# A change to a kernel

A Trainium2 kernel in raw Bass. Each change is traced through the code before it is run; then its result is given, and at the end why.

## The inputs

From the reference program:

~~~python
kernel_name = 'mk_metaformer_d4_conv_nchw256_r4_2789e0'
~~~

The reference program's inputs, by name, type and shape:

~~~text
x: float32 [4, 64, 16, 16]
L0_conv_W: float32 [64, 64]
L0_conv_b: float32 [64]
L0_ffn_Wr: float32 [64, 8]
L0_ffn_br: float32 [8]
L0_ffn_W1: float32 [8, 64, 128]
L0_ffn_b1: float32 [8, 128]
L0_ffn_W2: float32 [8, 128, 64]
L0_ffn_b2: float32 [8, 64]
L0_ffn_gamma: float32 [64]
L0_ffn_beta: float32 [64]
L1_conv_w1: float32 [64, 64, 1, 1]
L1_conv_b1: float32 [64]
L1_conv_w3: float32 [64, 64, 3, 3]
L1_conv_b3: float32 [64]
L1_conv_w5: float32 [64, 64, 5, 5]
L1_conv_b5: float32 [64]
L1_conv_wq: float32 [32, 64, 1, 1]
L1_conv_bq: float32 [32]
L1_conv_wk: float32 [32, 64, 1, 1]
L1_conv_bk: float32 [32]
L1_conv_wv: float32 [64, 64, 1, 1]
L1_conv_bv: float32 [64]
L1_conv_sigma: float32 []
L1_conv_ca_w1: float32 [4, 64, 1, 1]
L1_conv_ca_w2: float32 [64, 4, 1, 1]
L1_conv_sa_w: float32 [1, 2, 7, 7]
L1_conv_tail_w: float32 [64, 128, 1, 1]
L1_conv_tail_b: float32 [64]
L1_ffn_Wg: float32 [64, 8]
L1_ffn_bg: float32 [8]
L1_ffn_W1: float32 [8, 64, 256]
L1_ffn_b1: float32 [8, 256]
L1_ffn_W2: float32 [8, 256, 64]
L1_ffn_b2: float32 [8, 64]
L2_conv_conv_w: float32 [64, 256]
L2_conv_gamma: float32 [64]
L2_conv_beta: float32 [64]
L2_ffn_gate_w: float32 [64, 8]
L2_ffn_gate_b: float32 [8]
L2_ffn_W1: float32 [8, 64, 128]
L2_ffn_b1: float32 [8, 128]
L2_ffn_W2: float32 [8, 128, 64]
L2_ffn_b2: float32 [8, 64]
L3_conv_Wk: float32 [64, 64]
L3_conv_bk: float32 [64]
L3_conv_Wq: float32 [64, 64]
L3_conv_bq: float32 [64]
L3_conv_Wv: float32 [64, 64]
L3_conv_bv: float32 [64]
L3_conv_Wr: float32 [64, 64]
L3_conv_br: float32 [64]
L3_conv_w_dw: float32 [64, 2]
L3_ffn_gate_w: float32 [64, 8]
L3_ffn_gate_b: float32 [8]
L3_ffn_W1: float32 [8, 64, 128]
L3_ffn_b1: float32 [8, 128]
L3_ffn_W2: float32 [8, 128, 64]
L3_ffn_b2: float32 [8, 64]
~~~

## The kernel

This version passes the check below. Parts that the changes do not touch are left out, as marked.

~~~python
import math
import numpy as np
import concourse.bass as bass
from concourse import mybir
from contextlib import ExitStack
BATCH, CH, SIDE = 4, 64, 16
PIX = SIDE * SIDE
HALVES, INNER = 2, BATCH // 2
PART = HALVES * CH
PART_SCALE = 1024.0
COLS = INNER * PIX
TILES = COLS // 128
EXPERTS, TOP_K = 8, 2
HIDDEN = [128, 256, 128, 128]
PAD_SIDE = SIDE + 4
TAPS = 25
LEVELS = 3
LN_EPS = [1e-6, 1e-5, 1e-5, 1e-6, 1e-5, 1e-6, 1e-5, 1e-6, 1e-5]
# ... lines 19 to 34 left out
        at, spans[pack] = 0, {}
# ... lines 36 to 40 left out
def metaformer(nc, a):
    F32, F16, BF16 = mybir.dt.float32, mybir.dt.float16, mybir.dt.bfloat16
    ALU, ACT, AX = mybir.AluOpType, mybir.ActivationFunctionType, mybir.AxisListType.X
    mm, tr = nc.tensor.matmul, nc.tensor.transpose
    act = nc.scalar.activation
    V, G = nc.vector, nc.gpsimd
    SPANS, WIDTHS = pack_plan()
    with ExitStack() as ctx:
        def sb(name, shape, dt=F32):
            return ctx.enter_context(nc.sbuf_tensor(name, shape, dt))
        def sem(name):
            return ctx.enter_context(nc.semaphore(name))
        both = [ctx.enter_context(nc.psum_tensor(f"banks{2 * i}{2 * i + 1}", [128, 1024], F32)) for i in range(2)]
        bank = [both[i // 2][:, (i % 2) * 512:(i % 2 + 1) * 512] for i in range(4)]
# ... lines 55 to 70 left out
        gauss = sb("gauss", [128, 2 * 2 * PIX])
        squares = sb("squares", [PART, COLS])
        rstd = sb("rstd", [PART, COLS])
        normed = 3 * [sb(f"normed{k}", [PART, COLS]) for k in range(3)]
        x = [x_in] + (3 * [sb(f"x{k}", [PART, COLS]) for k in range(3)])[:8]
        split_x = [sb(f"split_x{h}", [128, COLS], F16) for h in range(HALVES)]
        padded = [sb(f"padded{h}", [128, INNER * PAD_SIDE * PAD_SIDE], F16) for h in range(HALVES)]
        hidden = [sb(f"hidden{i}", [128, 2 * COLS]) for i in range(3)]
        idle_work = sb("idle_work", [128, 512], BF16)
        last_wide = sb("last_wide", [PART, COLS])
        rest = sb("rest", [PART, COLS])
        term = [sb(f"term{i}", [PART, COLS]) for i in range(3)]
        total = sb("total", [PART, COLS])
        def P(p, name):
            o, w = SPANS[p][name]
            return pack[p][:, o:o + w]
        def chunk(t, j):
            return t[:, j * PIX:(j + 1) * PIX]
        def tile(t, i):
# ... lines 90 to 104 stand in the diff
        S = {n: sem(n) for n in names}
        block = ctx.enter_context(nc.Block())
        @block.sync
        def _(sp):
            sp.dma_start(x_in[:, :], a["x"]).then_inc(S["x_loaded"], 16)
            sp.dma_start(pack["l0"][:, :], a["pack_l0"]).then_inc(S["l0_loaded"], 16)
            sp.dma_start(stage[0][:, :], a["w1_0"]).then_inc(S["w1_loaded0"], 16)
            sp.dma_start(w2[0][:, :], a["w2_0"]).then_inc(S["w2_loaded0"], 16)
# ... lines 113 to 117 left out
            sp.dma_start(toeplitz[:, :], a["toeplitz"]).then_inc(S["toeplitz_loaded"], 16)
            sp.dma_start(pack["l2"][:, :], a["pack_l2"]).then_inc(S["l2_loaded"], 16)
            sp.dma_start(gauss[:, :], a["gauss"]).then_inc(S["gauss_loaded"], 16)
# ... lines 121 to 123 left out
            sp.dma_start(pack["l3"][:, :], a["pack_l3"]).then_inc(S["l3_loaded"], 16)
# ... lines 125 to 132 left out
        ekey, query, qtok = mixer[0], mixer[1], mixer[2:6]
# ... lines 134 to 136 left out
        l0 = {n: sb(f"l0_{n}", [128, 32]) for n in "logit shifted prob scaled shifted2 prob2 shifted3 first second".split()}
        l0_small = {n: sb(f"l0s_{n}", [128, 8]) for n in "peak sum inv load scale peak2 sum2 inv2 peak3 behind tanh half".split()}
        l0_weight = sb("l0_weight", [128, INNER * EXPERTS])
        l0_b2s = sb("l0_b2s", [128, INNER])
# ... lines 141 to 144 left out
        rt = {n: sb(f"rt_{n}", [128, 64]) for n in "logit shifted exp eq r oh1 rest oh2 mask picked weight rem less inverse".split()}
        rs_ = {n: sb(f"rts_{n}", [128, 8]) for n in "peak at peak2 sum inv".split()}
        parts = sb("parts", [128, TILES * 128], F16)
# ... lines 148 to 157 left out
        ca_in = sb("ca_in", [8, 2])
        ca = sb("ca", [128, 4 * INNER])
        sa = sb("sa", [128, COLS])
        sa_feat = sb("sa_feat", [128, 16])
        inv_z = sb("inv_z", [128, 8])
        corner_w = sb("corner_w", [128, 4 * 128])
        corner_part = sb("corner_part", [128, 3 * 128])
        z_rows = sb("z_rows", [128, 128])
# ... lines 166 to 188 stand in the diff
        ROOTS, EXPS = "abs_reciprocal_sqrt_and_small", "exp_and_others"
        NE = EXPERTS
        def grid(ap):
            return ap.rearrange("p (y x) -> p y x", x=SIDE)
        pads = [padded[h][:, :].rearrange("p (b y x) -> p b y x", b=INNER, y=PAD_SIDE) for h in range(2)]
        def spread_to(ap, n):
            g = ap.shape[1]
            return ap.unsqueeze(2).broadcast_to([ap.shape[0], g, n])
        def repeat(ap, n):
            return ap.unsqueeze(1).broadcast_to([ap.shape[0], n, ap.shape[1]])
        def g8(ap):
            return ap.rearrange("p (g e) -> p g e", e=8)
        class Steps:
            def __init__(self, eng, name):
                self.eng, self.sem, self.n = eng, S[name], 0
            def mark(self, ins):
                ins.then_inc(self.sem, 1)
                self.n += 1
                return self.n
            def link(self, ins):
                self.mark(ins)
                self.eng.wait_ge(self.sem, self.n)
# ... lines 211 to 230 left out
        def _(pe):
            def busy(n, out):
                cols = out.shape[-1]
                for _ in range(n):
                    mm(out, idle_work[:, 0:128], idle_work[:, 0:cols], start=True, stop=True)
            def center(k, j, src, ready):
                ready(j)
                mm(bank[4 + j][:, 0:PIX], P("first", "center"), chunk(src, j), start=True, stop=True)\
                    .then_inc(S["ln_centered"], 1)
            def average(k, j):
                pe.wait_ge(S["ln_squared"], 2 * k + j + 1)
# ... lines 242 to 253 left out
            def experts(l, k):
                fc, base = fc_of[l], unit_base[l]
# ... lines 256 to 269 left out
                def up_straight(u, j):
                    e, f = divmod(u, fc)
                    at = e * HIDDEN[l] + f * 128
# ... lines 273 to 280 left out
                def up_split(u):
                    e, f = divmod(u, fc)
                    at = e * HIDDEN[l] + f * 128
# ... lines 284 to 296 left out
                def spread(e):
                    at, r = e // 2 * 128, slice(64 * (e % 2), 64 * (e % 2) + 32)
# ... lines 299 to 319 left out
                def down_scaled(e):
# ... lines 321 to 324 left out
                    for j in range(INNER):
                        for h in range(HALVES):
                            at, g = h * 512 + j * PIX, 2 * j + h
# ... lines 328 to 389 left out
            for j in range(INNER):
                pe.wait_ge(S["l0_xn"], j + 1)
                for h in range(HALVES):
                    for m in range(2):
                        at = j * PIX + m * 128
# ... lines 395 to 401 left out
                    last = mm(tile(bank[(4, 7)[j]], i), tile(normed[0], i), P("l0", "W"), start=True, stop=True)
                last.then_inc(S["l0_t"], 1)
            busy(2, bank[5][:, :])
            for j in range(INNER):
                pe.wait_ge(S["l0_t_rows"], j + 1)
                pe.wait_ge(S["l0_simsq"], 2 * j + 2)
                for m in range(2):
                    for h in range(HALVES):
                        at = (2 * j + m) * 128 + 64 * h
# ... lines 411 to 446 left out
                    last = mm(tile(bank[1], i), tile(O, i), P("l1", "wv"), start=True, stop=True)
                last.then_inc(S["v_rows_ps"], 1)
            def distances(j):
# ... lines 450 to 452 left out
                for h in range(HALVES):
                    for m in range(2):
                        at = j * PIX + m * 128
# ... lines 456 to 461 left out
                    last = tr(tile(gate_ps[j], m), tile(gated, 2 * j + m), P("l0", "identity"))
                last.then_inc(S["c_tok"], 1)
            def spatial_gates(j):
                pe.wait_ge(S["toeplitz_loaded"], 16)
                pe.wait_ge(S["sa_in"], 2 * j + 2)
                for c in range(2):
                    for n in range(2):
                        for h in range(HALVES):
                            at = 8 * j + 4 * c + 2 * n + h
# ... lines 471 to 474 left out
            def attend(j, rows_=range(4)):
                pe.wait_ge(S["v_rows"], j + 1)
                pe.wait_ge(S["attn"], 2 * j + 2)
                for r in rows_:
                    for m in range(2):
                        for h in range(HALVES):
                            i = 2 * j + h
                            at = i * 512 + m * PIX + r
# ... lines 483 to 488 left out
            def tail(j):
                pairs = [("tail0", "cbam_done", cbam), ("tail1", "nonlocal_in", nonlocal_)]
# ... lines 491 to 534 left out
            tail(1)
# ... lines 536 to 538 left out
            busy(NORM_TAIL[4], bank[0][:, :])
            experts(1, 4)
            for j in range(INNER):
                pe.wait_ge(S["x_ready"], x_count(4, j))
                mm(bank[4 + j][:, 0:PIX].rearrange("p (a y w) -> p a y w", a=2, w=SIDE), P("first", "center"),
                   chunk(x[4], j).rearrange("p (y a w) -> p a y w", a=2, w=SIDE), start=True, stop=True)\
                    .then_inc(S["ln_centered"], 1)
            averages(5)
            pe.wait_ge(S["l2_loaded"], 16)
            pe.wait_ge(S["corner_w"], 7)
            y_ps = (bank[0][:, 0:PIX], bank[2][:, 0:PIX])
            corners = normed[5][:, :].rearrange("p (a n b) -> p a b n", a=2, b=2)
            in_rows = normed[5][:, :].rearrange("p (a j y w) -> p j y a w", a=2, j=INNER, w=SIDE)
            by_row = lambda out: out.rearrange("p (y a w) -> p y a w", a=2, w=SIDE)
            pe.wait_ge(S["ln_out"], 2 * 5 + 1)
            mm(by_row(y_ps[0]), P("l2", "w0"), in_rows[:, 0], start=True, stop=False)
            pe.wait_ge(S["ln_out"], 2 * 5 + 2)
            for c in range(4):
                last = mm(bank[1][:, 0:128], corners[:, c // 2, c % 2], corner_w[:, c * 128:(c + 1) * 128],
                          start=c == 0, stop=c == 3)
            last.then_inc(S["z_ps"], 1)
            mm(by_row(y_ps[1]), P("l2", "w0"), in_rows[:, 1], start=True, stop=False)
            pe.wait_ge(S["z_rows"], 1)
            for j in range(INNER):
                r = slice(64 * j, 64 * j + 64)
                mm(y_ps[j], z_rows[r, :], P("l2", "up")[r, :], start=False, stop=True).then_inc(S["y_ps"], 1)
            busy(6, bank[3][:, :])
            pe.wait_ge(S["bn_stats"], 1)
            mm(bank[4][:, 0:2], P("l2", "pair_mean"), bn[:, 6:8], start=True, stop=True).then_inc(S["bn_ps"], 1)
            busy(11, bank[3][:, :])
            norm(6, x[5], x_ready(5))
            experts(2, 6)
# ... lines 571 to 647 stand in the diff
        def _(sc):
            sc.dma_start(pack["first"][:, :], a["pack_first"]).then_inc(S["first_loaded"], 16)
            nc.scalar.preload_act_table_set(ROOTS)
            st = Steps(sc, "act_chain")
            def square(k, j):
                sc.wait_ge(S["ln_centered"], 2 * k + j + 1)
                act(chunk(squares, j), bank[4 + j][:, 0:PIX], ACT.Square).then_inc(S["ln_squared"], 1)
            def inverse_deviation(k, j):
                sc.wait_ge(S["ln_variance"], 2 * k + j + 1)
                act(chunk(rstd, j), bank[6 + j][:, 0:PIX], ACT.Abs_reciprocal_sqrt,
                    bias=P("first", "eps6" if LN_EPS[k] == 1e-6 else "eps5")).then_inc(S["ln_rstd"], 1)
# ... lines 659 to 663 left out
            def split(k, l):
                sc.wait_ge(S["ln_out"], 2 * k + 1)
                act(chunk(split_x[0], 0)[0:64, :], chunk(normed[k], 0)[0:64, :], ACT.Copy).then_inc(S["split_act"], 1)
                nc.scalar.preload_act_table_set("gelu_and_others")
            def tanh_half(out, in_):
                return act(out, in_, ACT.Tanh, scale=0.5)
            def experts(l, between):
                fc, base = fc_of[l], unit_base[l]
                for u in range(NE * fc):
                    e, f = divmod(u, fc)
                    if u >= 3:
                        sc.wait_ge(S["moe_y"], base + u - 2)
                    sc.wait_ge(S["moe_hidden"], base + u + 1)
                    act(hidden[u % 3][:, :], both[u % 2][:, :], ACT.Gelu,
                        bias=P(f"l{l}", "e_b1")[:, e * fc + f:e * fc + f + 1]).then_inc(S["moe_gelu"], 1)
# ... lines 679 to 681 left out
                    if u and u % fc == 0 and e < (NE - 2 if l else L0_KEPT):
                        sc.wait_ge(S["moe_y"], base + u)
                        act(y_sb[e], bank[4 + e % 2][:, :], ACT.Identity, bias=P(f"l{l}", "e_b2")[:, e:e + 1])\
# ... lines 685 to 687 left out
                if l:
                    sc.wait_ge(S["moe_wide"], NE * l)
                    act(last_wide[:, :], bank[7][:, :], ACT.Copy).then_inc(S["last_wide"], 1)
                nc.scalar.preload_act_table_set(ROOTS)
            def route_exp(l):
                def step(u):
                    if u == 0:
                        sc.wait_ge(S["route_shift"], l)
                        tanh_half(rt["exp"][:, :], rt["shifted"][:, :]).then_inc(S["route_exp"], 1)
                return step
            sc.wait_ge(S["first_loaded"], 16)
            for j in range(INNER):
                square(0, j)
            for j in range(INNER):
                sc.wait_ge(S["l0_q"], j + 1)
# ... lines 703 to 706 left out
            for i in range(BATCH):
                sc.wait_ge(S["l0_sim"], i + 1)
                act(relu_sim[:, i * 512:(i + 1) * 512], bank[i][:, :], ACT.Relu).then_inc(S["l0_relu"], 1)
            sc.wait_ge(S["w1_loaded0"], 16)
            act(w1_hi[0][:, :], stage[0][:, :], ACT.Copy).then_inc(S["w1_split0"], 1)
            norm(1)
            split(1, 0)
            def image_routing(u):
# ... lines 715 to 719 left out
                elif u == 3:
                    sc.wait_ge(S["l0_exp_in"], 3)
                    tanh_half(l0_small["tanh"][:, 0:4], l0_small["behind"][:, 0:4]).then_inc(S["l0_exp"], 1)
                elif u == 5:
                    sc.wait_ge(S["l0_b2s"], 2)
                    for j in range(INNER):
                        act(chunk(term[0], j), chunk(normed[1], j), ACT.Identity, bias=l0_b2s[:, j:j + 1])\
                            .then_inc(S["l0_base"], 1)
# ... lines 728 to 732 left out
            for j in range(INNER):
                if j:
                    inverse_deviation(3, 1)
                sc.wait_ge(S["ln_out"], 2 * 3 + j + 1)
                for h in range(HALVES):
                    act(pads[h][64 * h:64 * h + 64, j, 2:2 + SIDE, 2:2 + SIDE],
                        grid(chunk(normed[3], j)[64 * h:64 * h + 64, :]), ACT.Copy).then_inc(S["v_hi"], 1)
            nc.scalar.preload_act_table_set(EXPS)
            sc.wait_ge(S["pool_setup"], SETUP)
            def similarities(j):
                sc.wait_ge(S["neg_scale"], 1)
                marks = []
                for i in (2 * j, 2 * j + 1):
                    sc.wait_ge(S["dist"], i + 1)
                    cut = slice(i * 512, (i + 1) * 512)
                    marks.append(st.mark(act(simil[:, cut], bank[4 + i][:, :], ACT.Exp, scale=neg_scale[:, 0:1])))
                for i in (2 * j, 2 * j + 1):
                    cut = slice(i * 512, (i + 1) * 512)
                    sc.wait_ge(st.sem, marks[i - 2 * j])
                    act(attn[:, cut], simil[:, cut], ACT.Exp, bias=P("first", "minus_one")).then_inc(S["attn"], 1)
            def gate_pixels(j):
                sc.wait_ge(S["sa_ps"], j + 1)
                tanh_half(chunk(sa, j), gate_ps[j][:, 0:PIX]).then_inc(S["sa_map"], 1)
            for j in range(INNER):
                sc.wait_ge(S["conv_done"], j + 1)
                act(chunk(O, j), conv_ps[j][:, 0:PIX], ACT.Identity, bias=conv_b[:, 0:1],
                    accum_out=stats[:, 2 * j:2 * j + 1]).then_inc(S["conv_out"], 1)
                sc.wait_ge(S["qk_done"], j + 1)
                act(chunk(QK, j), qk_ps[j][:, 0:PIX], ACT.Identity, bias=P("l1", "qk_b")).then_inc(S["qk_sb"], 1)
                sc.wait_ge(S["qk_sb"], j + 1)
                for h in range(HALVES):
# ... lines 764 to 767 left out
                    if h == 0:
                        sc.wait_ge(S["ca_s"], j + 1)
# ... lines 770 to 776 left out
            split(4, 1)
            experts(1, route_exp(1))
            norm(5)
            sc.wait_ge(S["bn_var"], 1)
            act(bn[:, 13:14], bn[:, 11:12], ACT.Abs_reciprocal_sqrt, bias=P("first", "eps5")).then_inc(S["bn_rstd"], 1)
            sc.wait_ge(S["bn_ab"], 2)
            act(chunk(bn_relu, 1), bank[2][:, 0:PIX], ACT.Relu, bias=bn[:, 16:17], scale=bn[:, 14:15])\
                .then_inc(S["bn_out"], 1)
            norm(6)
# ... lines 786 to 818 stand in the diff
            act(query[:, :], bank[1][:, :], ACT.Copy).then_inc(S["qc_sb"], 1)
            nc.scalar.preload_act_table_set(ROOTS)
            norm(8)
            split(8, 3)
            experts(3, route_exp(3))
        @block.vector
        def _(ve):
            st = Steps(ve, "dve_chain")
            TT, TS, STT = V.tensor_tensor, V.tensor_scalar, V.scalar_tensor_tensor
            def rmax(out, in_):
                return V.tensor_reduce(out, in_, AX, ALU.max)
            def rsum(out, in_):
                return V.tensor_reduce(out, in_, AX, ALU.add)
            def norm_chunk(k, j):
                ve.wait_ge(S["ln_rstd"], 2 * k + j + 1)
                TT(chunk(normed[k], j), bank[4 + j][:, 0:PIX], chunk(rstd, j), ALU.mult).then_inc(S["ln_out"], 1)
# ... lines 835 to 837 left out
            def split_low(k, l, j):
                for h in ((0, 1), (1, 0))[j]:
                    if (j, h) == (0, 0):
                        ve.wait_ge(S["split_act"], l + 1)
                    else:
                        ve.wait_ge(S["split_pool"], 3 * l + 1 + (j and 2 - h))
                    here, other = slice(64 * h, 64 * h + 64), slice(64 - 64 * h, 128 - 64 * h)
                    TT(chunk(split_x[h], j)[other, :], chunk(normed[k], j)[here, :], chunk(split_x[h], j)[here, :],
                       ALU.subtract).then_inc(S["split_lo"], 1)
            def first_at_peak(below, n, rank, out):
                c = lambda name: rt[name][:, 0:n]
                s = lambda name: rs_[name][:, 0:n // 8]
                st.link(STT(c("r"), below, 0.0, rank[:, 0:n], ALU.is_equal, ALU.mult))
                st.link(rmax(s("at"), g8(c("r"))))
                st.link(TT(g8(out), g8(c("r")), spread_to(s("at"), 8), ALU.is_equal))
            def without_first(values, n):
                st.link(STT(rt["rest"][:, 0:n], rt["oh1"][:, 0:n], -3e38, values, ALU.mult, ALU.add))
                st.link(rmax(rs_["peak2"][:, 0:n // 8], g8(rt["rest"][:, 0:n])))
            def exp_of(t, n):
                st.link(TS(rt["less"][:, 0:n], t, -1.0, 1.0, ALU.mult, ALU.add))
                st.link(V.reciprocal(rt["inverse"][:, 0:n], rt["less"][:, 0:n]))
                st.link(STT(t, t, 1.0, rt["inverse"][:, 0:n], ALU.add, ALU.mult))
# ... lines 860 to 899 left out
            def experts(l):
                base, k, terms = unit_base[l] + NE * fc_of[l], NE * (l - 1), (NE - 1) * l
# ... lines 902 to 950 left out
            def squared(i):
                ve.wait_ge(S["l0_relu"], i + 1)
                cut = slice(i * 512, (i + 1) * 512)
# ... lines 954 to 967 left out
            for j in range(INNER):
                ve.wait_ge(S["ln_rstd"], 2 * 1 + j + 1)
                STT(chunk(normed[1], j), bank[4 + j][:, 0:PIX], 1.0, chunk(rstd, j), ALU.mult, ALU.mult,
                    accum_out=usum[:, j:j + 1]).then_inc(S["ln_out"], 1)
# ... lines 972 to 1089 left out
            def token_features(j):
# ... lines 1091 to 1094 left out
                ve.wait_ge(st.sem, summed)
                TS(sa_feat[:, 8 * j:8 * j + 4], sa_feat[:, 8 * j:8 * j + 4], 1.0 / CH, None, ALU.mult)\
                    .then_inc(S["sa_in"], 1)
            def gate_both(j):
                ve.wait_ge(S["sa_map"], j + 1)
                STT(chunk(cbam, j), chunk(sa, j), 1.0, chunk(gated, j), ALU.add, ALU.mult).then_inc(S["cbam_done"], 1)
# ... lines 1101 to 1108 left out
            def add_input(j):
                ve.wait_ge(S["tail"], j + 1)
# ... lines 1111 to 1127 left out
            by_corner_row = normed[5][:, :].rearrange("p (a j n) -> p j a n", a=2, j=INNER)
            halves = lambda t: t.rearrange("p (a n) -> p a n", a=2)
            for j in range(INNER):
                ve.wait_ge(S["ln_rstd"], 2 * 5 + j + 1)
                TT(by_corner_row[:, j], halves(bank[4 + j][:, 0:PIX]), halves(chunk(rstd, j)), ALU.mult)\
                    .then_inc(S["ln_out"], 1)
            y_ps = (bank[0][:, 0:PIX], bank[2][:, 0:PIX])
            ve.wait_ge(S["z_ps"], 1)
            V.tensor_copy(z_rows[:, :], bank[1][:, 0:128]).then_inc(S["z_rows"], 1)
            for j in range(INNER):
                ve.wait_ge(S["y_ps"], j + 1)
                counted = st.mark(V.bn_stats(bn_parts[:, 6 * j:6 * j + 6], y_ps[j]))
            ve.wait_ge(st.sem, counted)
            V.bn_aggr(bn[:, 6:8], bn_parts[:, :]).then_inc(S["bn_stats"], 1)
            ve.wait_ge(S["bn_ps"], 1)
            ve.wait_ge(S["bn_stats"], 1)
            st.link(TT(bn[:, 10:11], bn[:, 6:7], bank[4][:, 0:1], ALU.subtract))
            STT(bn[:, 11:12], bn[:, 10:11], bn[:, 10:11], bank[4][:, 1:2], ALU.mult, ALU.add).then_inc(S["bn_var"], 1)
            st.link(TS(bn[:, 15:16], bank[4][:, 0:1], -1.0, None, ALU.mult))
            ve.wait_ge(S["l2_loaded"], 16)
            ve.wait_ge(S["bn_rstd"], 1)
            TT(bn[:, 14:15], bn[:, 13:14], P("l2", "gamma"), ALU.mult).then_inc(S["bn_ab"], 1)
            ve.wait_ge(S["bn_ab"], 1)
            STT(bn[:, 16:17], bn[:, 15:16], bn[:, 14:15], P("l2", "beta"), ALU.mult, ALU.add).then_inc(S["bn_ab"], 1)
            ve.wait_ge(S["bn_ab"], 2)
            st.link(TS(chunk(bn_relu, 0), y_ps[0], bn[:, 14:15], bn[:, 16:17], ALU.mult, ALU.add))
            STT(chunk(x[5], 0), chunk(bn_relu, 0), 0.0, chunk(x[4], 0), ALU.max, ALU.add).then_inc(S["x_ready"], 1)
            ve.wait_ge(S["bn_out"], 1)
            TT(chunk(x[5], 1), chunk(bn_relu, 1), chunk(x[4], 1), ALU.add).then_inc(S["x_ready"], 1)
            norm(6)
            route(6, 2)
# ... lines 1159 to 1216 stand in the diff
                st.mark(TT(g64(att_exp[:, j * 192:(j + 1) * 192]), g64(att_exp[:, j * 192:(j + 1) * 192]),
                           repeat(P("l3", "dw1_row"), 3), ALU.mult))
                st.link(V.reciprocal(att_inv[:, c], att_z[:, c]))
                mine = mix_sum[:, j * 64:(j + 1) * 64]
                for v in range(3):
# ... lines 1222 to 1234 stand in the diff
            experts(3)
        @block.gpsimd
        def _(po):
            po.dma_start(pack["l1"][:, :], a["pack_l1"]).then_inc(S["l1_loaded"], 16)
            po.dma_start(select[:, :], a["select"]).then_inc(S["small_loaded"], 16)
            po.dma_start(ident16[:, :], a["identity16"]).then_inc(S["small_loaded"], 16)
            po.dma_start(ca2[:, :], a["ca2"]).then_inc(S["small_loaded"], 16)
            setup = Steps(po, "pool_setup")
            G.memset(ones[:, :], 1.0).then_inc(S["ones_set"], 1)
            for h in range(HALVES):
                G.memset(padded[h][:, :], 0.0).then_inc(S["borders_zero"], 1)
                po.wait_ge(S["borders_zero"], h + 1)
            for h in range(HALVES):
# ... lines 1248 to 1255 stand in the diff
            setup.link(G.tensor_tensor(conv_b[:, :], sig2[:, :], P("l1", "cb5"), ALU.add))
            setup.link(G.tensor_scalar(P("l1", "tail0"), P("l1", "tail0"), 0.5, None, ALU.mult))
            po.wait_ge(S["conv_loaded"], 48)
            taps = conv5[:, :].rearrange("p (y x o) -> p y x o", y=5, x=5)
            t3 = conv3[:, :].rearrange("p (y x o) -> p y x o", y=3, x=3)
            for y in range(3):
                G.tensor_tensor(taps[:, 1 + y, 1:4, :], taps[:, 1 + y, 1:4, :], t3[:, y, :, :], ALU.add)\
                    .then_inc(S["pool_chain"], 1)
            po.wait_ge(S["pool_chain"], 4)
            G.tensor_tensor(taps[:, 2, 2, :], taps[:, 2, 2, :], conv1[:, :], ALU.add).then_inc(S["pool_chain"], 1)
            po.wait_ge(S["pool_chain"], 5)
            G.tensor_copy(conv_hi[:, :], conv5[:, :]).then_inc(S["conv_split"], 1)
            w = [P("l2", f"w{i + 1}") for i in range(3)]
            part = [corner_part[:, i * 128:(i + 1) * 128] for i in range(3)]
            corner = [corner_w[:, i * 128:(i + 1) * 128] for i in range(4)]
            def corner_parts():
                po.wait_ge(S["l2_loaded"], 16)
                G.tensor_tensor(part[0], w[0], w[1], ALU.add).then_inc(S["corner_w"], 1)
                G.tensor_tensor(part[1], w[0], w[1], ALU.subtract).then_inc(S["corner_w"], 1)
                G.tensor_tensor(part[2], w[1], w[0], ALU.subtract).then_inc(S["corner_w"], 1)
            def corners_01():
                po.wait_ge(S["corner_w"], 3)
                G.tensor_tensor(corner[0], part[0], w[2], ALU.add).then_inc(S["corner_w"], 1)
                G.tensor_tensor(corner[1], part[1], w[2], ALU.subtract).then_inc(S["corner_w"], 1)
            def corners_23():
                G.tensor_tensor(corner[2], part[2], w[2], ALU.subtract).then_inc(S["corner_w"], 1)
                G.tensor_tensor(corner[3], w[2], part[0], ALU.subtract).then_inc(S["corner_w"], 1)
            def gated_recall():
                po.wait_ge(S["l3_loaded"], 16)
                G.tensor_tensor(bias_out[:, :], P("l3", "br"), P("l3", "dw0"), ALU.mult).then_inc(S["pool_setup"], 1)
                G.tensor_tensor(wr_scaled[:, :], P("l3", "wr"), P("l3", "dw0_row"), ALU.mult)\
                    .then_inc(S["pool_setup"], 1)
            def split(k, l):
                for j, h in ((0, 1), (1, 1), (1, 0)):
                    po.wait_ge(S["ln_out"], 2 * k + j + 1)
                    r = slice(64 * h, 64 * h + 64)
                    G.tensor_copy(chunk(split_x[h], j)[r, :], chunk(normed[k], j)[r, :]).then_inc(S["split_pool"], 1)
            def split_low(k, l):
                po.wait_ge(S["split_pool"], 3 * l + 3)
                for h in (1, 0):
                    here, other = slice(64 * h, 64 * h + 64), slice(64 - 64 * h, 128 - 64 * h)
                    G.tensor_tensor(chunk(split_x[h], 1)[other, :], chunk(normed[k], 1)[here, :],
                                    chunk(split_x[h], 1)[here, :], ALU.subtract).then_inc(S["split_lo"], 1)
            def scale_w2():
                po.wait_ge(S["l0_weight"], 1)
                po.wait_ge(S["w2_loaded0"], 16)
                for e in (L0_KEPT + 2, L0_KEPT + 3):
                    scaled_w2(G, e).then_inc(S["l0_w2s_pool"], 1)
# ... lines 1304 to 1313 left out
            po.wait_ge(S["conv_split"], 1)
# ... lines 1315 to 1321 left out
            g64 = lambda t: t.rearrange("p (g c) -> p g c", c=64)
# ... lines 1323 to 1343 left out
def _gauss_levels():
    maps, low = [], np.eye(PIX)
    for i in range(LEVELS - 1):
# ... lines 1347 to 1361 left out
        low = nxt
    both = np.concatenate([m.T for m in maps], axis=1).astype(np.float32)
# ... lines 1364 to 1370 left out
    both = np.einsum("ay,bx->abyx", line, line).reshape(PIX // 4, PIX) * 0.5
    return _stacked_rows(both.astype(np.float32))
def kernel(**inputs):
# ... lines 1374 to 1390 left out
    tail = v["L1_conv_tail_w"][:, :, 0, 0]
# ... lines 1392 to 1439 left out
    at = np.arange(SIDE)[:, None] - np.arange(SIDE)[None, :] + 15
# ... lines 1441 to 1453 left out
~~~

## The check

Each version is built for the chip and then run in the instruction-level simulator with its race detector on. The run must end, and the outputs must be finite and agree with the reference within bounds. A version can fail by a data race, a semaphore race, a deadlock, NaN or inf, wrong values, a read of memory that it has not written, or a refusal by the build. The simulator fills memory that was never written with NaN and refuses most reads of bytes that still belong to an earlier tile. The race detector takes semaphore waits and drains, with what follows from them, as order. Queue order serves between TensorE's matmuls and transposes, except in the row-tile case below; on another engine it does not order a compute instruction's write after an earlier compute instruction's read, whatever the distance. It also counts as data races, when nothing orders them, two engines on one PSUM bank and 32-partition quadrant, reads included; two matmuls from different row tiles of one tiling mode into one bank and quadrant; and two Pool instructions in which different Q7 cores both read or both write the same 16 partitions, the cores being counted from each operand's start partition. A wait on an engine's compute instruction covers its earlier compute instructions. Most reads of SBUF or PSUM bytes last written under another tensor's name are refused, padding included.

## Change 1, to the kernel above

~~~diff
--- before.py
+++ after.py
@@ -90,15 +90,15 @@
             return t[:, i * 128:(i + 1) * 128]
         names = """act_chain ao_ps att_exp att_in att_ps attn bn_ab bn_out bn_ps bn_rstd bn_stats bn_var
             borders_zero c_tok ca_e ca_h ca_in ca_r ca_s ca_top cbam_done conv_done conv_loaded
-            conv_out conv_split corner_w ctx_ps ctx_sb dist dve_chain e_key e_lev field_bias final_ps
-            first_loaded gated_c gauss_loaded idle_work_zero k_ps l0_exp l0_exp_in l0_first l0_base l0_b2s l0_loaded l0_mixed
+            conv_out conv_split corner_w ctx_ps ctx_sb dist dve_chain e_key e_lev0 e_lev e_tok_ps field_bias final_ps
+            first_loaded gated_c gauss_loaded idle_work_zero k_ps key_peak l0_exp l0_exp_in l0_first l0_base l0_b2s l0_loaded l0_mixed
             l0_q l0_relu l0_rn l0_sim l0_simsq l0_t l0_t_rows l0_term l0_w2s l0_w2s_pool l0_weight l0_xn
-            l1_loaded l2_loaded l3_loaded lap_ps lap_sb last_wide ln_centered ln_out ln_rstd ln_squared
+            l1_loaded l2_loaded l3_loaded lap_bias lap_ps lap_sb lap_tok_ps last_wide ln_centered ln_out ln_rstd ln_squared
             ln_variance mix_ps mix_w moe_gelu moe_hidden moe_term moe_total moe_wide moe_y
             moe_y_first moe_y_sb neg_scale nonlocal_in ones_set out_stored pool_chain pool_setup q_exp q_in q_inv
             q_max q_ps q_sb qc_ps qc_sb qk_done qk_lin qk_sb qk_sq route_exp route_logits route_logits0
             route_parts routed route_rows route_shift route_transposed sa_in sa_map sa_ps small_loaded
-            split_act split_lo split_pool tail toeplitz_loaded tok_a tok_d tok_ps v3_ps v3_rows
+            split_act split_lo split_pool tail toeplitz_loaded tok_e tok_e0 tok_ek tok_l e0_ps ek_ps v3_ps v3_rows
             v_hi v_lo v_rows v_rows_ps vtok vtok_ps w1_loaded0 w1_loaded1 w1_loaded2 w1_loaded3
             w1_split0 w1_split1 w1_split2 w1_split3 w2_loaded0 w2_loaded1 w2_loaded2 w2_loaded3 x_loaded
             x_ready y_ps z_ps z_rows""".split()
@@ -166,23 +166,24 @@
         bn = sb("bn", [128, 24])
         bn_parts = sb("bn_parts", [128, 2 * 6])
         fbias = sb("fbias", [128, 8])
-        peak = sb("peak", [128, 8])
+        key_peak = sb("key_peak", [128, 2])
         Z = sb("Z", [128, 8])
         iZ = sb("iZ", [128, 8])
         spare = [buf[:, i * COLS:(i + 1) * COLS] for buf in hidden for i in range(2)]
-        elev, lap = spare[0:3], spare[3:5]
+        elev0, elev, lap = spare[0], spare[1:3], spare[3:5]
         spare = [buf[:, i * COLS:(i + 1) * COLS] for buf in (relu_sim, sq_sim) for i in range(4)]
         y_sb = spare
-        tok = dict(zip("v l1 l2 ek e0 e1 e2 value".split(), spare))
+        tok = dict(zip("v ek e0 value".split(), spare))
+        tok_e, tok_l = spare[4:6], spare[6:8]
         qs = sb("qs", [128, 24])
-        ctx_bd = sb("ctx_bd", [128, 256])
-        mix_bd = sb("mix_bd", [128, 256])
+        context = sb("context", [128, 128])
+        mix = sb("mix", [128, 128])
         att_exp = sb("att_exp", [128, 6 * 64])
         att_peak, att_bias, att_z, att_inv = (sb(f"att_{n}", [128, 6]) for n in "peak bias z inv".split())
         mix_sum = sb("mix_sum", [128, 128])
         wr_scaled = sb("wr_scaled", [128, 64])
         bias_out = sb("bias_out", [128, 1])
-        SETUP = 9
+        SETUP = 7
         L0_KEPT = 4
         w2_scaled = [buf[:, i * 256:(i + 1) * 256] for buf in (rest, last_wide) for i in range(2)]
         l0_image = l0["logit"]
@@ -571,77 +572,103 @@
             norm(7, x[6], x_ready(6))
             U = normed[7]
             pe.wait_ge(S["l3_loaded"], 16)
-            pe.wait_ge(S["gauss_loaded"], 16)
-            pe.wait_ge(S["ln_out"], 16)
-            for i in range(TILES):
-                last = tr(tile(bank[3], i), tile(U, i), P("l0", "identity"))
-            last.then_inc(S["vtok_ps"], 1)
-            mm(bank[0][:, :], P("l3", "wk"), U[:, :], start=True, stop=True).then_inc(S["k_ps"], 1)
-            pe.wait_ge(S["vtok"], 1)
-            for j in range(INNER):
+            att_ps = (bank[7], bank[0])
+            def input_tokens(j):
+                pe.wait_ge(S["ln_out"], 2 * 7 + j + 1)
+                for n in range(2):
+                    last = tr(tile(bank[j], n), tile(U, 2 * j + n), P("l0", "identity"))
+                last.then_inc(S["vtok_ps"], 1)
+            def keys(j):
+                mm(bank[2 + j][:, 0:PIX], P("l3", "wk"), chunk(U, j), start=True, stop=True).then_inc(S["k_ps"], 1)
+            def blur(j):
+                pe.wait_ge(S["vtok"], j + 1)
                 levels = lambda t: t.rearrange("p (v n) -> p v n", v=2)
                 for n in range(2):
                     lone, shared = ((slice(0, 80), slice(176, 256))[n], slice(80, 176))
-                    for cut in ((lone, shared), (shared, lone))[n]:
-                        last = mm(levels(bank[4 + j][:, :])[:, :, cut], tile(tok["v"], 2 * j + n),
-                                  levels(gauss[:, n * 512:(n + 1) * 512])[:, :, cut],
-                                  start=n == 0 or cut == lone, stop=n == 1 or cut == lone)
+                    for part in ((lone, shared), (shared, lone))[n]:
+                        last = mm(levels(bank[4 + j][:, :])[:, :, part], tile(tok["v"], 2 * j + n),
+                                  levels(gauss[:, n * 512:(n + 1) * 512])[:, :, part],
+                                  start=n == 0 or part == lone, stop=n == 1 or part == lone)
                 last.then_inc(S["lap_ps"], 1)
-            for i in range(TILES):
-                last = mm(tile(bank[1], i), tile(U, i), P("l3", "wq"), start=True, stop=True)
-            last.then_inc(S["q_ps"], 1)
-            def to_tokens(b, src):
+            def to_tokens(b, src, done):
                 for i in range(TILES):
                     last = tr(tile(bank[b], i), tile(src, i), P("l0", "identity"))
-                last.then_inc(S["tok_ps"], 1)
+                last.then_inc(S[done], 1)
+            def attention(j):
+                for v in range(LEVELS):
+                    e, low, base = (tok["e0"], tok["v"], 2 * j) if v == 0 else (tok_e[j], tok_l[j], 2 * (v - 1))
+                    for n in range(2):
+                        for h in range(HALVES):
+                            at = (base + n) * 128 + 64 * h
+                            last = mm(att_ps[j][64 * h:64 * h + 64, v * 64:(v + 1) * 64], e[:, at:at + 64],
+                                      low[:, at:at + 64], start=n == 0, stop=n == 1)
+                last.then_inc(S["att_ps"], 1)
+            input_tokens(0)
+            keys(0)
+            input_tokens(1)
+            pe.wait_ge(S["gauss_loaded"], 16)
+            blur(0)
+            keys(1)
+            blur(1)
+            pe.wait_ge(S["e_lev0"], 2)
+            pe.wait_ge(S["vtok"], 1)
+            to_tokens(0, elev0, "e0_ps")
+            for i in range(TILES):
+                last = mm(tile(bank[6], i), tile(U, i), P("l3", "wq"), start=True, stop=True)
+            last.then_inc(S["q_ps"], 1)
+            pe.wait_ge(S["lap_sb"], 1)
+            to_tokens(1, lap[0], "lap_tok_ps")
             pe.wait_ge(S["e_lev"], 2)
-            to_tokens(6, elev[0])
+            to_tokens(4, elev[0], "e_tok_ps")
+            for i in range(TILES):
+                last = mm(tile(bank[7], i), tile(U, i), P("l3", "wv"), start=True, stop=True)
+            last.then_inc(S["v3_ps"], 1)
+            pe.wait_ge(S["lap_sb"], 2)
+            pe.wait_ge(S["e_key"], 1)
+            to_tokens(2, lap[1], "lap_tok_ps")
+            pe.wait_ge(S["e_lev"], 4)
+            to_tokens(5, elev[1], "e_tok_ps")
             pe.wait_ge(S["e_key"], 2)
-            to_tokens(0, ekey)
-            for i in range(TILES):
-                last = mm(tile(bank[2], i), tile(U, i), P("l3", "wv"), start=True, stop=True)
-            last.then_inc(S["v3_ps"], 1)
-            pe.wait_ge(S["lap_sb"], 4)
-            to_tokens(7, lap[0])
+            to_tokens(3, ekey, "ek_ps")
             pe.wait_ge(S["v3_rows"], 1)
-            to_tokens(2, lap[1])
-            pe.wait_ge(S["e_lev"], 6)
-            to_tokens(3, elev[1])
-            to_tokens(4, elev[2])
-            pe.wait_ge(S["tok_a"], 2)
+            pe.wait_ge(S["tok_e0"], 1)
+            pe.wait_ge(S["tok_l"], 1)
+            pe.wait_ge(S["tok_e"], 1)
+            attention(0)
+            pe.wait_ge(S["tok_l"], 2)
+            pe.wait_ge(S["tok_e"], 2)
+            attention(1)
+            pe.wait_ge(S["q_max"], 1)
+            pe.wait_ge(S["tok_ek"], 1)
             for j in range(INNER):
                 for n in range(2):
                     for h in range(HALVES):
                         at = (2 * j + n) * 128 + 64 * h
-                        last = mm(bank[5][64 * h:64 * h + 64, j * 64:(j + 1) * 64], tok["value"][:, at:at + 64],
+                        last = mm(bank[6][64 * h:64 * h + 64, j * 64:(j + 1) * 64], tok["value"][:, at:at + 64],
                                   tok["ek"][:, at:at + 64], start=n == 0, stop=n == 1)
             last.then_inc(S["ctx_ps"], 1)
-            pe.wait_ge(S["tok_a"], 4)
-            pe.wait_ge(S["tok_d"], 2)
-            for j in range(INNER):
-                for v, (en, ln) in enumerate((("e0", "v"), ("e1", "l1"), ("e2", "l2"))):
-                    for n in range(2):
-                        for h in range(HALVES):
-                            at = (2 * j + n) * 128 + 64 * h
-                            last = mm(bank[6 + j][64 * h:64 * h + 64, v * 64:(v + 1) * 64], tok[en][:, at:at + 64],
-                                      tok[ln][:, at:at + 64], start=n == 0, stop=n == 1)
-                last.then_inc(S["att_ps"], 1)
-                if j == 0:
-                    pe.wait_ge(S["ctx_sb"], 2)
-                    for b in range(INNER):
-                        last = mm(bank[0][:, b * 64:(b + 1) * 64], ctx_bd[:, b * 128:(b + 1) * 128], wr_scaled[:, :],
-                                  start=True, stop=True)
-                    last.then_inc(S["mix_ps"], 1)
+            pe.wait_ge(S["ctx_sb"], 1)
+            for j in range(INNER):
+                for h in range(HALVES):
+                    r = slice(64 * h, 64 * h + 64)
+                    last = mm(bank[6][r, j * 64:(j + 1) * 64], context[r, j * 64:(j + 1) * 64], wr_scaled[r, :],
+                              start=True, stop=True)
+            last.then_inc(S["mix_ps"], 1)
+            busy(3, bank[4][:, :])
             pe.wait_ge(S["q_sb"], 1)
             for i in range(TILES):
                 last = tr(tile(bank[1], i), tile(qtok[3], i), P("l0", "identity"))
             last.then_inc(S["qc_ps"], 1)
-            busy(8, bank[3][:, :])
+            busy(4, bank[4][:, :])
             pe.wait_ge(S["qc_sb"], 1)
             for j in range(INNER):
-                pe.wait_ge(S["mix_w"], 2 * j + 2)
-                mm(bank[1 + j][:, 0:PIX], mix_bd[:, j * 128:(j + 1) * 128], chunk(query, j), start=True, stop=True)\
-                    .then_inc(S["final_ps"], 1)
+                pe.wait_ge(S["mix_w"], j + 1)
+                for h in range(HALVES):
+                    r = slice(64 * h, 64 * h + 64)
+                    last = mm(bank[2 + j][r, 0:PIX], mix[r, j * 64:(j + 1) * 64], chunk(query, j)[r, :], start=True, stop=True)
+                last.then_inc(S["final_ps"], 1)
+                if j == 0:
+                    busy(3, bank[4][:, :])
             norm(8, x[7], x_ready(7))
             experts(3, 8)
         @block.scalar
@@ -786,33 +813,39 @@
             split(6, 2)
             experts(2, route_exp(2))
             norm(7)
+            for j in range(INNER):
+                sc.wait_ge(S["vtok_ps"], j + 1)
+                act(chunk(tok["v"], j), bank[j][:, 0:PIX], ACT.Copy).then_inc(S["vtok"], 1)
             nc.scalar.preload_act_table_set(EXPS)
-            sc.wait_ge(S["vtok_ps"], 1)
-            act(tok["v"][:, :], bank[3][:, :], ACT.Copy).then_inc(S["vtok"], 1)
+            def exp_of(out, in_, c):
+                return act(out, in_, ACT.Exp, bias=fbias[:, c:c + 1], accum_out=Z[:, c:c + 1])
+            def levels(j):
+                sc.wait_ge(S["lap_bias"], j + 1)
+                for v in range(2):
+                    exp_of(chunk(elev[j], v), chunk(bank[4 + j], v), 2 + 3 * j + 1 + v).then_inc(S["e_lev"], 1)
             sc.wait_ge(S["field_bias"], 1)
             for j in range(INNER):
-                act(chunk(elev[0], j), chunk(normed[7], j), ACT.Exp, bias=fbias[:, 2 + 3 * j:3 + 3 * j],
-                    accum_out=Z[:, 2 + 3 * j:3 + 3 * j]).then_inc(S["e_lev"], 1)
-            for j in range(INNER):
-                sc.wait_ge(S["field_bias"], 2)
-                act(chunk(ekey, j), chunk(bank[0], j), ACT.Exp, bias=fbias[:, j:j + 1], accum_out=Z[:, j:j + 1])\
-                    .then_inc(S["e_key"], 1)
-            for j in range(INNER):
-                sc.wait_ge(S["field_bias"], 3 + j)
-                for v in range(2):
-                    c = 2 + 3 * j + 1 + v
-                    act(chunk(elev[1 + v], j), chunk(lap[v], j), ACT.Exp, bias=fbias[:, c:c + 1],
-                        accum_out=Z[:, c:c + 1]).then_inc(S["e_lev"], 1)
-            for n, (b, name) in enumerate(((6, "e0"), (0, "ek"), (3, "e1"), (4, "e2"))):
-                sc.wait_ge(S["tok_ps"], (1, 2, 5, 6)[n])
-                act(tok[name][:, :], bank[b][:, :], ACT.Copy).then_inc(S["tok_a"], 1)
+                exp_of(chunk(elev0, j), chunk(normed[7], j), 2 + 3 * j).then_inc(S["e_lev0"], 1)
+            levels(0)
+            sc.wait_ge(S["e0_ps"], 1)
+            act(tok["e0"][:, :], bank[0][:, :], ACT.Copy).then_inc(S["tok_e0"], 1)
+            sc.wait_ge(S["field_bias"], 2)
+            exp_of(chunk(ekey, 0), bank[2][:, 0:PIX], 0).then_inc(S["e_key"], 1)
+            levels(1)
+            sc.wait_ge(S["e_tok_ps"], 1)
+            act(tok_e[0][:, :], bank[4][:, :], ACT.Copy).then_inc(S["tok_e"], 1)
+            exp_of(chunk(ekey, 1), bank[3][:, 0:PIX], 1).then_inc(S["e_key"], 1)
             sc.wait_ge(S["q_in"], 1)
             act(qtok[2][:, :], qtok[1][:, :], ACT.Exp).then_inc(S["q_exp"], 1)
+            sc.wait_ge(S["e_tok_ps"], 2)
+            act(tok_e[1][:, :], bank[5][:, :], ACT.Copy).then_inc(S["tok_e"], 1)
+            sc.wait_ge(S["ek_ps"], 1)
+            act(tok["ek"][:, :], bank[3][:, :], ACT.Copy).then_inc(S["tok_ek"], 1)
             for j in range(INNER):
                 sc.wait_ge(S["att_in"], j + 1)
                 for v in range(3):
                     c = 3 * j + v
-                    act(att_exp[:, c * 64:(c + 1) * 64], bank[6 + j][:, v * 64:(v + 1) * 64], ACT.Exp,
+                    act(att_exp[:, c * 64:(c + 1) * 64], (bank[7], bank[0])[j][:, v * 64:(v + 1) * 64], ACT.Exp,
                         scale=iZ[:, 2 + c:3 + c], bias=att_bias[:, c:c + 1], accum_out=att_z[:, c:c + 1])\
                         .then_inc(S["att_exp"], 1)
             sc.wait_ge(S["qc_ps"], 1)
@@ -1159,58 +1192,57 @@
             experts(2)
             norm(7)
             pairs = lambda t: t.rearrange("p (b n) -> p b n", b=INNER)
-            pk = lambda c: peak[:, c:c + 3 * (INNER - 1) + 1:3]
-            ve.wait_ge(S["ln_out"], 16)
-            st.link(rmax(pk(2), pairs(normed[7][:, :])))
-            TS(fbias[:, 2:2 + 4:3], pk(2), -1.0, None, ALU.mult).then_inc(S["field_bias"], 1)
-            ve.wait_ge(S["l3_loaded"], 16)
-            ve.wait_ge(S["k_ps"], 1)
-            st.link(rmax(peak[:, 0:2], pairs(bank[0][:, :])))
-            st.link(TS(peak[:, 0:2], peak[:, 0:2], P("l3", "bk"), None, ALU.add))
-            STT(fbias[:, 0:2], peak[:, 0:2], -1.0, P("l3", "bk").broadcast_to([128, 2]), ALU.mult, ALU.add)\
-                .then_inc(S["field_bias"], 1)
-            for j in range(INNER):
+            g64 = lambda t: t.rearrange("p (g c) -> p g c", c=64)
+            def minus_peak(out, in_):
+                return V.tensor_reduce(out, in_, AX, ALU.max, negate=True)
+            def key_peaks(j):
+                ve.wait_ge(S["k_ps"], j + 1)
+                minus_peak(key_peak[:, j:j + 1], bank[2 + j][:, 0:PIX]).then_inc(S["key_peak"], 1)
+            def details(j):
                 ve.wait_ge(S["lap_ps"], j + 1)
                 c = 2 + 3 * j + 1
-                st.mark(rmax(peak[:, c:c + 2], pairs(bank[4 + j][:, :])))
-                for v in range(2):
-                    V.tensor_copy(chunk(lap[v], j), chunk(bank[4 + j], v)).then_inc(S["lap_sb"], 1)
-                ve.wait_ge(st.sem, st.n)
-                ve.wait_ge(S["lap_sb"], 2 * j + 2)
-                TS(fbias[:, c:c + 2], peak[:, c:c + 2], -1.0, None, ALU.mult).then_inc(S["field_bias"], 1)
+                minus_peak(fbias[:, c:c + 2], pairs(bank[4 + j][:, :])).then_inc(S["lap_bias"], 1)
+                V.tensor_copy(lap[j], bank[4 + j][:, :]).then_inc(S["lap_sb"], 1)
+            ve.wait_ge(S["ln_out"], 16)
+            minus_peak(fbias[:, 2:2 + 4:3], pairs(normed[7][:, :])).then_inc(S["field_bias"], 1)
+            ve.wait_ge(S["l3_loaded"], 16)
+            key_peaks(0)
+            details(0)
+            key_peaks(1)
+            ve.wait_ge(S["key_peak"], 2)
+            STT(fbias[:, 0:2], key_peak[:, :], P("l3", "bk"), P("l3", "bk").broadcast_to([128, 2]), ALU.subtract, ALU.add)\
+                .then_inc(S["field_bias"], 1)
+            details(1)
             ve.wait_ge(S["q_ps"], 1)
-            g64 = lambda t: t.rearrange("p (g c) -> p g c", c=64)
-            q_added = st.mark(TT(g64(qtok[0][:, :]), g64(bank[1][:, :]), repeat(P("l3", "bq_row"), 8), ALU.add))
-            ve.wait_ge(S["v3_ps"], 1)
-            TT(g64(tok["value"][:, :]), g64(bank[2][:, :]), repeat(P("l3", "bv_row"), 8), ALU.add).then_inc(S["v3_rows"], 1)
+            q_added = st.mark(TT(g64(qtok[0][:, :]), g64(bank[6][:, :]), repeat(P("l3", "bq_row"), 8), ALU.add))
             ve.wait_ge(st.sem, q_added)
             rmax(qs[:, 0:8], g64(qtok[0][:, :])).then_inc(S["q_max"], 1)
-            for n, (b, name) in enumerate(((7, "l1"), (2, "l2"))):
-                ve.wait_ge(S["tok_ps"], 3 + n)
-                V.tensor_copy(tok[name][:, :], bank[b][:, :]).then_inc(S["tok_d"], 1)
-            ve.wait_ge(S["pool_setup"], SETUP + 2)
-            ve.wait_ge(S["ctx_ps"], 1)
-            for h in range(HALVES):
-                r = slice(64 * h, 64 * h + 64)
-                by_pair = ctx_bd[r, 0:256].rearrange("p (b c) -> p b c", b=2)[:, :, 64 * h:64 * h + 64]
-                V.tensor_copy(by_pair, bank[5][r, 0:128].rearrange("p (b c) -> p b c", b=2)).then_inc(S["ctx_sb"], 1)
+            ve.wait_ge(S["lap_tok_ps"], 1)
+            V.tensor_copy(tok_l[0], bank[1][:, :]).then_inc(S["tok_l"], 1)
+            ve.wait_ge(S["v3_ps"], 1)
+            TT(g64(tok["value"][:, :]), g64(bank[7][:, :]), repeat(P("l3", "bv_row"), 8), ALU.add).then_inc(S["v3_rows"], 1)
+            ve.wait_ge(S["lap_tok_ps"], 2)
+            V.tensor_copy(tok_l[1], bank[2][:, :]).then_inc(S["tok_l"], 1)
             ve.wait_ge(S["e_key"], 2)
-            ve.wait_ge(S["e_lev"], 6)
+            ve.wait_ge(S["e_lev0"], 2)
+            ve.wait_ge(S["e_lev"], 4)
             st.link(V.reciprocal(iZ[:, :], Z[:, :]))
+            def attention_peaks(j):
+                c = slice(3 * j, 3 * j + 3)
+                ve.wait_ge(S["att_ps"], j + 1)
+                st.link(rmax(att_peak[:, c], g64((bank[7], bank[0])[j][:, 0:192])))
+                STT(att_bias[:, c], att_peak[:, c], -1.0, iZ[:, 2 + 3 * j:5 + 3 * j], ALU.mult, ALU.mult)\
+                    .then_inc(S["att_in"], 1)
+            attention_peaks(0)
+            attention_peaks(1)
             ve.wait_ge(S["q_exp"], 1)
             st.link(rsum(qs[:, 8:16], g64(qtok[2][:, :])))
             V.reciprocal(qs[:, 16:24], qs[:, 8:16]).then_inc(S["q_inv"], 1)
-            for j in range(INNER):
-                c = slice(3 * j, 3 * j + 3)
-                ve.wait_ge(S["att_ps"], j + 1)
-                st.link(rmax(att_peak[:, c], g64(bank[6 + j][:, 0:192])))
-                STT(att_bias[:, c], att_peak[:, c], -1.0, iZ[:, 2 + 3 * j:5 + 3 * j], ALU.mult, ALU.mult)\
-                    .then_inc(S["att_in"], 1)
-                if j == 0:
-                    ve.wait_ge(S["mix_ps"], 1)
-                    for b in range(INNER):
-                        st.mark(TS(mix_sum[:, b * 64:(b + 1) * 64], bank[0][:, b * 64:(b + 1) * 64], iZ[:, b:b + 1], None,
-                                   ALU.mult))
+            ve.wait_ge(S["pool_setup"], SETUP + 2)
+            ve.wait_ge(S["ctx_ps"], 1)
+            V.tensor_copy(context[:, :], bank[6][:, 0:128]).then_inc(S["ctx_sb"], 1)
+            ve.wait_ge(S["mix_ps"], 1)
+            st.link(TT(g64(mix_sum[:, :]), g64(bank[6][:, 0:128]), spread_to(iZ[:, 0:2], 64), ALU.mult))
             for j in range(INNER):
                 c = slice(3 * j, 3 * j + 3)
                 ve.wait_ge(S["att_exp"], 3 * j + 3)
@@ -1222,13 +1254,10 @@
                     e, inv = att_exp[:, (3 * j + v) * 64:(3 * j + v + 1) * 64], att_inv[:, 3 * j + v:3 * j + v + 1]
                     if v < 2:
                         st.link(STT(mine, e, inv, mine, ALU.mult, ALU.add))
-                for h in range(HALVES):
-                    r = slice(64 * h, 64 * h + 64)
-                    STT(mix_bd[r, j * 128 + 64 * h:j * 128 + 64 * h + 64], e[r, :], inv[r, :], mine[r, :],
-                        ALU.mult, ALU.add).then_inc(S["mix_w"], 1)
+                STT(mix[:, j * 64:(j + 1) * 64], e, inv, mine, ALU.mult, ALU.add).then_inc(S["mix_w"], 1)
             for j in range(INNER):
                 ve.wait_ge(S["final_ps"], j + 1)
-                STT(chunk(x[7], j), bank[1 + j][:, 0:PIX], bias_out[:, 0:1], chunk(x[6], j), ALU.add, ALU.add)\
+                STT(chunk(x[7], j), bank[2 + j][:, 0:PIX], bias_out[:, 0:1], chunk(x[6], j), ALU.add, ALU.add)\
                     .then_inc(S["x_ready"], 1)
             norm(8)
             route(8, 3)
@@ -1248,8 +1277,6 @@
                 setup.link(G.memset(R[h][64:96, :], 1.0))
                 setup.link(G.memset(L[h][32:64, :], 1.0))
             setup.link(G.memset(v_rows[:, :].rearrange("p (g c) -> p g c", c=65)[:, :, 64:65], 1.0))
-            setup.link(G.memset(ctx_bd[:, :], 0.0))
-            setup.link(G.memset(mix_bd[:, :], 0.0))
             po.wait_ge(S["l1_loaded"], 16)
             G.tensor_tensor(sig2[:, :], P("l1", "cb1"), P("l1", "cb3"), ALU.add).then_inc(S["pool_chain"], 1)
             po.wait_ge(S["pool_chain"], 1)
~~~

### Trace

**Step 1. Hunks in order.**
- Names: drops `tok_a tok_d tok_ps`; adds `e_lev0 e_tok_ps key_peak lap_bias lap_tok_ps tok_e tok_e0 tok_ek tok_l e0_ps ek_ps`.
- Buffers: `peak` becomes `key_peak` [128,2]; `ctx_bd`/`mix_bd` [128,256] become `context`/`mix` [128,128]; `elev` is split into `elev0` and `elev`, and most `tok` slots are renumbered; `SETUP` 9→7.
- TensorE level 3: per-chunk tokens (banks 0,1), keys (2,3), blur (4,5), q (6), v (7), attention (7,0), ctx and mix (6), final (2,3).
- ScalarE: copies `tok["v"]`; exponentials of the detail levels now read banks 4,5; new token copies; attention banks.
- VectorE: negated peaks, whole-bank `lap` copies, `context`, `mix`.
- Last two: one STT for `mix` and final banks; two Pool memsets removed.

**Step 2. Names and space.** Eleven names in, three out. Every new `S[...]` used in the printed hunks appears in the list. The count stays below the 256 on the core, of which some are reserved. SBUF shrinks: `context` and `mix` take 1 KiB per partition against 2 KiB. The two removed `setup.link` memsets match `SETUP` 9→7, and `SETUP + 2` still counts the two `gated_recall` increments. No other printed line reads `peak`, `ctx_bd` or `mix_bd`; lines left out cannot be checked.

**Step 3. Slot layout.** `hidden` gives six slots: `elev0`=0, `elev`=1,2, `lap`=3,4, all disjoint. `spare` is then rebound to the eight slots of `relu_sim` and `sq_sim`: v 0, ek 1, e0 2, value 3, `tok_e` 4,5, `tok_l` 6,7. `lap[j]` now holds two levels of 256 pixels for chunk `j`, one image in each 64-partition half. Transposed tile 2(v-1)+n is read in `attention` with `base = 2 * (v - 1)`, `at = (base + n) * 128 + 64 * h`. For v=2, n=1, h=1, at = 448, last column 511. For v=0, `base = 2 * j` matches the chunk order of `elev0` and `tok["v"]`. Indices agree.

**Step 4. First TensorE part.** `input_tokens(0)` waits `ln_out` 15 and writes bank 0; ScalarE copies at `vtok_ps` 1. `keys(0)` writes bank 2. `input_tokens(1)` waits 16. `blur(0)` writes bank 4 after `ln_out` 16, so VectorE's `norm_chunk` reads of banks 4 and 5 are past. `blur(1)` waits `vtok` 2, which also frees banks 0 and 1. Within blur, n=0 starts lone then shared; n=1 adds to shared, whose bits are still set, then starts its own lone. The accumulation holds.

**Step 5. Who reads bank 4 after `lap_ps`?** VectorE, `details(0)`:
`minus_peak(fbias[:, c:c + 2], pairs(bank[4 + j][:, :])).then_inc(S["lap_bias"], 1)`
`V.tensor_copy(lap[j], bank[4 + j][:, :]).then_inc(S["lap_sb"], 1)`
ScalarE, `levels(0)`:
`sc.wait_ge(S["lap_bias"], j + 1)`
`exp_of(chunk(elev[j], v), chunk(bank[4 + j], v), 2 + 3 * j + 1 + v).then_inc(S["e_lev"], 1)`

Is the VectorE copy ordered against the ScalarE Exp? `lap_bias` reaches 1 when the reduction ends, before the copy issued next. ScalarE's other waits ahead are `vtok_ps` 2 and `field_bias` 1; the latter comes from the `normed[7]` peak, ahead of `details(0)`. ScalarE never waits on `lap_sb`; only TensorE does. In the other direction, the copy waits on `lap_ps` only, and VectorE's first `e_lev` wait comes far later. Nothing orders the pair.

Both accesses cover all 128 partitions of one bank. The Trainium skill's PSUM page says the collision applies per bank and quadrant, ScalarE reads against VectorE reads included. The check counts reads too. In the removed code ScalarE took its input from `chunk(lap[v], j)` in SBUF, so this pairing is new.

**Step 6. The second trip.** For j=1, ScalarE has passed `field_bias` 2, which VectorE raises after `details(0)` but before `details(1)`. It then waits `lap_bias` 2 and reads bank 5, while the copy of bank 5 into `lap[1]` is the next VectorE instruction. The same pair is open again.

**Step 7. Key banks, for contrast.** VectorE reads banks 2 and 3 in `key_peaks`. ScalarE reads bank 2 only after `field_bias` 2, whose STT waits `key_peak` 2. That pair is ordered. The bias is (−max − bk) + bk = −max, as the old expression gave.

**Step 8. Bank reuse.** Bank 4 is overwritten by `to_tokens(4, elev[0], ...)` after `lap_sb` 1 and `e_lev` 2: both readers done. Bank 5 has `lap_sb` 2 and `e_lev` 4. Bank 2 has `e_key` 1; bank 3 has `e_key` 2. Attention in bank 7 follows `v3_rows`; bank 0 follows `tok_e0`. Ctx in bank 6 follows `q_max`, behind the q add. Final in banks 2,3 follows `tok_l` 2 and `tok_ek`, both already waited.

**Step 9. Row tiles.** The mix and final products use 64-row operands at partitions 0 and 64, writing output partitions 0–63 and 64–127. Different row tiles reach one bank but different quadrants. The mix overwrite of bank 6 waits `ctx_sb`, so the earlier full-row writes and VectorE's read are past. This closes cleanly.

**Step 10. Waits for a cycle.** TensorE's `lap_sb`, `e_lev`, `e_key` and `v3_rows` are raised in an order that VectorE and ScalarE reach without needing later TensorE work: ScalarE's `e0_ps` precedes `levels(1)`, and `e0_ps` needs only `e_lev0` 2 and `vtok`. VectorE's `attention_peaks` needs `att_ps`, which needs `tok_l` 2 and `tok_e` 2; ScalarE's `q_exp` ahead of `tok_e` 2 needs `q_in`, whose raising line is left out. No cycle shows. Whether `negate=True` is accepted by `tensor_reduce` the Trainium skill does not say.

**Step 11. Weighing.** The unordered VectorE copy and ScalarE Exp on banks 4 and 5 exist on every schedule, as no semaphore joins them. No printed line shows an earlier build failure or hang. The forecast is a data race by PSUM bank conflict, first on bank 4 in level 3.

Verdict before the run: it fails with a data race (chance of passing: 4 in 100).

### Result

The version failed with a data race.

~~~text
PsumBankConflict: PSUM bank conflict (core 0): Activation READ(bank4) and the earlier DVE READ(bank4) both use PSUM bank 4, partitions 0-31, and nothing orders them: the earlier instruction is DVE instruction #237 and engine Activation is only synchronized with DVE instructions through #236.
Prior Instruction I-2056 : DVE TensorCopy out=[dt.float32@hidden1_set+512:[[1024, 128], [1, 512]]] in=[dt.float32@bank4_set:[[512, 128], [1, 512]]]  update:S[lap_sb]++1
Current Instruction I-1490 : ACT Activation wait:S[lap_bias]>=1 out=[dt.float32@hidden0_set+512:[[1024, 128], [1, 256]], dt.float32@Z_set+3:[[8, 128], [1, 1]]] in=[dt.float32@bank4_set:[[512, 128], [1, 256]], dt.float32@fbias_set+3:[[8, 128], [1, 1]], 1, 0] func=ActivationFunctionType.Exp  update:S[e_lev]++1
  F
~~~

## Trying a fix

Steps 5 and 6 found this fault. DVE instruction #237 is the TensorCopy I-2056 that raises `lap_sb`; Activation I-1490 waits for `lap_bias` 1, which covers DVE only through #236. ScalarE needs a wait for `lap_sb` before each bank's exponentials; one line in `levels` serves banks 4 and 5.

~~~diff
--- before.py
+++ after.py
@@ -822,4 +822,5 @@
             def levels(j):
                 sc.wait_ge(S["lap_bias"], j + 1)
+                sc.wait_ge(S["lap_sb"], j + 1)
                 for v in range(2):
                     exp_of(chunk(elev[j], v), chunk(bank[4 + j], v), 2 + 3 * j + 1 + v).then_inc(S["e_lev"], 1)
~~~

Each copy raises `lap_sb` after it has read its bank, so the Exp reads of banks 4 and 5 now follow it. The copies need only `lap_ps` and earlier VectorE work, none of which waits for `levels`, so no cycle arises. No count or space changes. The remaining risk is a fault hidden behind this first message, in left-out lines such as the Pool part of level 3; the printed bank hand-overs look ordered. Chance of passing: 88 in 100.

The patched version passed the check.

The run confirms that the added wait orders each Exp after the VectorE copy of its bank; the patched version was not run on a chip. It cures the fault and keeps the direct PSUM read. The overlap of copy and Exp on one bank that it rules out is the fault itself. Issuing the copy ahead of the reduction in `details` would also serve, as `lap_bias` would then cover it; no run tested that.

## Why change 1 failed

The rule comes from the message and the Trainium skill's PSUM page: two engines on one PSUM bank and quadrant conflict, reads included.

Before the change, the SBUF reads of `chunk(lap[v], j)` stood behind `field_bias` 3 + j, which VectorE raised only after `ve.wait_ge(S["lap_sb"], 2 * j + 2)`.

A chip would be harmed if the accesses overlap, which nothing in the failing version prevents. This kernel on a chip: not run.

The trace in hindsight. Step 5 decided it, and step 6 extended it to bank 5, which the message does not name.

Step 10 is false in "`e0_ps` needs only `e_lev0` 2 and `vtok`": earlier TensorE waits on `l3_loaded` and `gauss_loaded` 16 also stand in its queue. Both are DMA increments from the sync queue, and the kernel before the change waited on them too, so the slip adds no cycle.

Step 10 rested on a left-out `q_in` line, and step 2 left unseen readers of the dropped buffers open.

The patched version settles the `negate=True` doubt for the build and the check. Its pass also bears out steps 8 to 10 on bank reuse, row tiles and the absence of a cycle, as far as the check reaches.

To carry over. When a change lets ScalarE read a PSUM bank directly that VectorE also reads, check that each VectorE access of the same bank and quadrant is ordered before or after the ScalarE read. An increment on a reduction covers VectorE's instructions up to it, but not the copy issued after it.
